# A change to a kernel

A Trainium2 kernel in raw Bass. Each change is traced through the code before it is run; then its result is given, and at the end why.

## The reference

~~~python
import numpy as np
import jax
import jax.numpy as jnp
def _softmax(x, axis=-1):
    return jax.nn.softmax(x, axis=axis)
def _gelu(x):
    return jax.nn.gelu(x, approximate=True)
def _silu(x):
    return jax.nn.silu(x)
def _sigmoid(x):
    return jax.nn.sigmoid(x)
def _layernorm(x, axis=-1, eps=1e-05):
    m = jnp.mean(x, axis=axis, keepdims=True)
    v = jnp.var(x, axis=axis, keepdims=True)
    return (x - m) / jnp.sqrt(v + eps)
def _scatter_add(tgt, idx, src, axis=0):
    return tgt.at[idx].add(src)
def _segment_sum(src, seg, n):
    return jax.ops.segment_sum(src, seg, n)
kernel_name = 'mk_gnn_ffn_d1_gnn_r8_8d9202'
def setup_inputs(seed: int=0):
    np.random.seed(seed)
    _w = jnp.asarray
    def _rec_inputs():
        import jax
        import jax.numpy as jnp
        _gk = jax.random.key(seed)
        x = -0.0002117 + 1 * jax.random.normal(jax.random.fold_in(_gk, 1), (6250, 256), jnp.float32)
        _s = jax.random.randint(jax.random.fold_in(_gk, 2), (100000,), 0, 6250, jnp.int32)
        _d = jax.random.randint(jax.random.fold_in(_gk, 3), (100000,), 0, 6250, jnp.int32)
        _loop = jnp.arange(6250, dtype=jnp.int32)
        src = jnp.concatenate([_s, _d, _loop])
        dst = jnp.concatenate([_d, _s, _loop])
        _o = jnp.argsort(dst, stable=True)
        src = src[_o]
        dst = dst[_o]
        return (x, src, dst)
    x, src, dst = _rec_inputs()
    def _L0_gnn_setup():
        import jax, jax.numpy as jnp
        import numpy as np
        key = jax.random.key(seed)
        k0, k1, k2 = jax.random.split(key, 3)
        N, E, C_IN, C_HID = (12500, 200000, 256, 256)
        x = jax.random.normal(k0, (N, C_IN), dtype=jnp.float32)
        edge_index = jax.random.randint(k1, (2, E), 0, N, dtype=jnp.int64)
        W = jax.random.normal(k2, (C_IN, C_HID), dtype=jnp.float32) / np.sqrt(C_IN).astype(np.float32)
        b = jnp.zeros((C_HID,), dtype=jnp.float32)
        prelu_a = jnp.full((C_HID,), 0.25, dtype=jnp.float32)
        return {'x': x, 'edge_index': edge_index, 'k_centers': 7, 'W': W, 'b': b, 'prelu_a': prelu_a}
    _L0_gnn_all = _L0_gnn_setup()
    _L0_gnn_in = {k: v for k, v in _L0_gnn_all.items() if k in ('W', 'b', 'prelu_a')}
    del _L0_gnn_all
    def _L0_ffn_setup():
        import math
        import jax, jax.numpy as jnp
        import numpy as np
        CAPACITY_FACTOR = 1.25
        TOP_K = 2
        LN_EPS = 1e-05
        def _layer_norm(x, gamma, beta):
            mu = jnp.mean(x, axis=-1, keepdims=True)
            var = jnp.var(x, axis=-1, keepdims=True)
            return (x - mu) * jax.lax.rsqrt(var + LN_EPS) * gamma + beta
        key = jax.random.key(seed)
        ks = jax.random.split(key, 4)
        B, S, D, F, E = (8, 512, 256, 512, 8)
        x = jax.random.normal(ks[0], (B, S, D), dtype=jnp.float32)
        Wr = jax.random.normal(ks[1], (D, E), dtype=jnp.float32) / np.sqrt(D)
        br = jnp.zeros((E,), jnp.float32)
        W1 = jax.random.normal(ks[2], (E, D, F), dtype=jnp.float32) / np.sqrt(D)
        b1 = jnp.zeros((E, F), jnp.float32)
        W2 = jax.random.normal(ks[3], (E, F, D), dtype=jnp.float32) / np.sqrt(F)
        b2 = jnp.zeros((E, D), jnp.float32)
        gamma = jnp.ones((D,), jnp.float32)
        beta = jnp.zeros((D,), jnp.float32)
        return {'x': x, 'Wr': Wr, 'br': br, 'W1': W1, 'b1': b1, 'W2': W2, 'b2': b2, 'gamma': gamma, 'beta': beta}
    _L0_ffn_all = _L0_ffn_setup()
    _L0_ffn_in = {k: v for k, v in _L0_ffn_all.items() if k in ('Wr', 'br', 'W1', 'b1', 'W2', 'b2', 'gamma', 'beta')}
    del _L0_ffn_all
    return {'x': x, 'src': src, 'dst': dst, 'L0_gnn_W': _L0_gnn_in['W'], 'L0_gnn_b': _L0_gnn_in['b'], 'L0_gnn_prelu_a': _L0_gnn_in['prelu_a'], 'L0_ffn_Wr': _L0_ffn_in['Wr'], 'L0_ffn_br': _L0_ffn_in['br'], 'L0_ffn_W1': _L0_ffn_in['W1'], 'L0_ffn_b1': _L0_ffn_in['b1'], 'L0_ffn_W2': _L0_ffn_in['W2'], 'L0_ffn_b2': _L0_ffn_in['b2'], 'L0_ffn_gamma': _L0_ffn_in['gamma'], 'L0_ffn_beta': _L0_ffn_in['beta']}
def reference(x, src, dst, L0_gnn_W, L0_gnn_b, L0_gnn_prelu_a, L0_ffn_Wr, L0_ffn_br, L0_ffn_W1, L0_ffn_b1, L0_ffn_W2, L0_ffn_b2, L0_ffn_gamma, L0_ffn_beta):
    import jax
    import jax.numpy as jnp
    def _L0_gnn_ref(x, edge_index, k_centers, W, b, prelu_a):
        import jax, jax.numpy as jnp
        import numpy as np
        N = x.shape[0]
        loop = jnp.arange(N, dtype=edge_index.dtype)
        src = jnp.concatenate([edge_index[0], loop])
        dst = jnp.concatenate([edge_index[1], loop])
        deg = jax.ops.segment_sum(jnp.ones_like(dst, dtype=x.dtype), dst, num_segments=N)
        dinv = jnp.where(deg > 0, jax.lax.rsqrt(deg), jnp.zeros_like(deg))
        norm = dinv[src] * dinv[dst]
        h = x @ W
        out = jax.ops.segment_sum(h[src] * norm[:, None], dst, num_segments=N) + b
        return jnp.where(out > 0, out, prelu_a * out)
    def _L0_ffn_ref(x, Wr, br, W1, b1, W2, b2, gamma, beta):
        import math
        import jax, jax.numpy as jnp
        import numpy as np
        CAPACITY_FACTOR = 1.25
        TOP_K = 2
        LN_EPS = 1e-05
        def _layer_norm(x, gamma, beta):
            mu = jnp.mean(x, axis=-1, keepdims=True)
            var = jnp.var(x, axis=-1, keepdims=True)
            return (x - mu) * jax.lax.rsqrt(var + LN_EPS) * gamma + beta
        B, S, D = x.shape
        E = Wr.shape[1]
        N = B * S
        K = TOP_K
        logits = jnp.mean(x, axis=1) @ Wr + br
        routing_weights = jax.nn.softmax(logits, axis=-1)
        capacity = float(math.ceil(N * CAPACITY_FACTOR / E))
        expected_loads = routing_weights.sum(axis=0) * (N / B)
        scale = jnp.where(expected_loads > capacity, capacity / expected_loads, 1.0)
        routing_weights = jax.nn.softmax(routing_weights * scale, axis=-1)
        rw_tok = jnp.broadcast_to(routing_weights[:, None, :], (B, S, E)).reshape(N, E)
        top_w, top_i = jax.lax.top_k(rw_tok, K)
        top_w = jax.nn.softmax(top_w, axis=-1)
        xf = x.reshape(N, D)
        h = jax.nn.gelu(jnp.einsum('nd,edf->enf', xf, W1) + b1[:, None, :], approximate=False)
        y = jnp.einsum('enf,efd->end', h, W2) + b2[:, None, :]
        w_dense = jnp.zeros((N, E), x.dtype).at[jnp.arange(N)[:, None], top_i].add(top_w)
        out = jnp.einsum('ne,end->nd', w_dense, y).reshape(B, S, D)
        out = _layer_norm(out + x, gamma, beta)
        return out
    edge_index = jnp.stack([src, dst])
    x = x + _L0_gnn_ref(_layernorm(x, axis=-1), edge_index, 7, L0_gnn_W, L0_gnn_b, L0_gnn_prelu_a)
    x = x + _L0_ffn_ref(_layernorm(x, axis=-1)[None], L0_ffn_Wr, L0_ffn_br, L0_ffn_W1, L0_ffn_b1, L0_ffn_W2, L0_ffn_b2, L0_ffn_gamma, L0_ffn_beta)[0]
    return x
_drawn_inputs = setup_inputs
def setup_inputs(seed=0):
    import zlib
    import numpy as np
    out = dict(_drawn_inputs(seed))
    spreads = {'L0_gnn_b': (0.0, 0.1),
     'L0_gnn_prelu_a': (0.25, 0.6),
     'L0_ffn_br': (0.0, 0.1),
     'L0_ffn_b1': (0.0, 0.373),
     'L0_ffn_b2': (0.0, 0.1),
     'L0_ffn_gamma': (1.0, 0.2),
     'L0_ffn_beta': (0.0, 0.1)}
    factors = {'L0_ffn_Wr': 8.0}
    for name, (base, spread) in spreads.items():
        noise = np.random.default_rng([zlib.crc32(name.encode()), seed]).standard_normal(out[name].shape)
        drawn = base * np.exp(spread * noise) if base else spread * noise
        out[name] = jnp.asarray(drawn.astype(out[name].dtype))
    for name, factor in factors.items():
        out[name] = (out[name] * factor).astype(out[name].dtype)
    return out
~~~

## The kernel

This version passes the check below. Parts that the changes do not touch are left out, as marked.

~~~python
from contextlib import ExitStack
import concourse.bass as bass
from concourse import mybir
ALU = mybir.AluOpType
ACT = mybir.ActivationFunctionType
AXX = mybir.AxisListType.X
F32 = mybir.dt.float32
F32R = mybir.dt.float32r
BF16 = mybir.dt.bfloat16
I32 = mybir.dt.int32
U32 = mybir.dt.uint32
ds = bass.ds
P = 128
LN_EPS = 1e-5
CAPACITY_FACTOR = 1.25
TOP_K = 2
# ... lines 17 to 27 stand in the diff
def edge_columns(E):
    assert RANGE % (2 * SC) == 0
    return -(-(-(-E // P)) // RANGE) * RANGE
def padded_edges(E):
    return P * edge_columns(E) + max(P * U, edge_columns(E))
def gnn_ffn_kernel(nc, a, out, E):
    x, src, dst, pairs = a["x"], a["src"], a["dst"], a["pairs"]
    N, D = out.shape
    NX, _, F = a["W1"].shape
    T = -(-N // P)
    REST = N - (T - 1) * P
    KD, KF = D // P, F // P
    COLS = edge_columns(E)
    EDGES = P * COLS
    KEYS = GN * T
    SHIFT = 9
    THIRD = (1 << SHIFT) // CPG + 1
    assert all(r // CPG == r * THIRD >> SHIFT for r in range(ROWS))
    MID = KEYS // 2
# ... lines 47 to 54 stand in the diff
    BIG = float(EDGES)
# ... lines 56 to 65 stand in the diff
    with ExitStack() as ctx:
        def sb(name, shape, dt=F32):
            return ctx.enter_context(nc.sbuf_tensor(name, shape, dt))
        def sem(name):
            return ctx.enter_context(nc.semaphore(name))
# ... lines 71 to 73 left out
        iota_src = sb("iota_src", [P, P, SC], BF16)
        iota_key = sb("iota_key", [P, KEYS, SG], BF16)
        order = sb("order", [ROWS, ROWS], BF16)
        ones = sb("ones", [P, P])
        zero = sb("zero", [P, P])
        dinv = sb("dinv", [P, T])
# ... lines 80 to 82 left out
        slope_bc = sb("slope_bc", [P, D])
        gamma_bc = sb("gamma_bc", [P, D])
        beta_bc = sb("beta_bc", [P, D])
# ... lines 86 to 104 stand in the diff
        hot_key = sb("hot_key", [P, 2, WIN_AT[CPG]], BF16)
        raw = sb("raw", [ROWS, 2, P, 2], I32)
        blk_i = sb("blk_i", [ROWS, P], I32)
        wide = sb("wide", [ROWS, P])
        place_row = sb("place_row", [ROWS, P], BF16)
# ... lines 110 to 115 stand in the diff
        mean = sb("mean", [P, T])
        sd = sb("sd", [P, T])
        rstd = sb("rstd", [P, T])
# ... lines 119 to 121 left out
        x1 = sb("x1", [P, 2, D])
        zst = sb("zst", [P, 2, D])
# ... lines 124 to 133 left out
        WORD = 4
        TAB_AT = nc.sbuf_usable_end - (T * 2 * D + 2 * P * T) * WORD
        TAB_AT -= TAB_AT % 64
        ADJ_AT = TAB_AT + T * 2 * D * WORD
        REGION_END = ADJ_AT + 2 * P * T * WORD
        assert nc.sbuf_base <= TAB_AT, (nc.sbuf_base, TAB_AT)
        def tenants(at, end=REGION_END):
            place_at = [at]
            def take(name, shape, dt=F32):
                size = 2 if dt == BF16 else WORD
                for n in shape[1:]:
                    size *= n
                t = nc.alloc_sbuf_tensor_at(name, shape, dt, offset=place_at[0])
                place_at[0] += -(-size // 64) * 64
                assert place_at[0] <= end
                return t
            return take
# ... lines 151 to 167 stand in the diff
        dst_gen = room("dst_gen", [P, COLS], I32)
        hit = room("hit", [P, T, NRANGE])
        cand = room("cand", [P, T, NRANGE])
# ... lines 171 to 180 left out
        room = tenants(TAB_AT)
# ... lines 182 to 197 left out
        banks = [ctx.enter_context(nc.psum_tensor(f"bank{i}", [P, 512], F32)) for i in range(8)]
        h_ps, turn_ps, deg = banks[0:2], banks[2:4], banks[4]
        cum_ps, off_ps, flag_ps = banks[5], banks[6], banks[7]
        adj_ps, acc, zsum, rt_ps = banks[0:SG], banks[4:6], banks[6], banks[7]
# ... lines 202 to 206 left out
        consts = sem("consts")
# ... lines 208 to 211 left out
        dve_pro = sem("dve_pro")
        sd_made = sem("sd_made")
        xn_ready = sem("xn_ready")
# ... lines 215 to 224 stand in the diff
        starts_out = sem("starts_out")
        starts_in = sem("starts_in")
        hi_made = sem("hi_made")
        lo_made = sem("lo_made")
# ... lines 229 to 277 left out
        y_made = sem("y_made")
        norm = sem("norm")
        pow_ready = sem("pow_ready")
# ... lines 281 to 298 stand in the diff
        def hold(eng, semaphore, value):
            eng.wait_ge(semaphore, value)
            eng.sem_inc(held, 1)
        def tile(buf, t):
# ... lines 303 to 309 stand in the diff
                    eng.value_load(table[0:1, 2, ds(d, 1)], min_val=0, max_val=MAXB * T))
        def x1_group(g, n):
            return x1_dram[ds(g * (GT * P), n * P), :].rearrange("(t p) d -> p t d", p=P)
        @block.sync
        def _(sp):
            sp.sem_inc(res_free, 2)
            sp.dma_start(dst_all[:, 0:COLS], dst[0:EDGES].rearrange("(p c) -> p c", p=P)).then_inc(edges_in, 16)
            with nc.allow_non_contiguous_dma(reason="the edge after each partition's last, once"):
                sp.dma_start(dst_all[:, COLS:COLS + 1], dst[COLS:COLS + EDGES].rearrange("(p c) -> p c", p=P)[:, 0:1]).then_inc(edges_in, 16)
# ... lines 319 to 330 left out
            with sp.If(is_dense(sp)):
                def load_edges(d, k):
                    hold(sp, raw_free, d + 1)
                    for g in range(GROUPS):
                        e = nc.s_assert_within(sp.value_load(starts_row[0:1, ds(d * GROUPS + g, 1)]), 0, EDGES,
                                               skip_runtime_bounds_check_because="counts of edges sum to at most all of them")
                        sp.dma_start(raw[g * CPG:(g + 1) * CPG, k, :, :].rearrange("j p s -> j (p s)"),
                                     pairs[ds(e, P * CPG), :].rearrange("(j p) s -> j (p s)", j=CPG)).then_inc(raw_in[k], 16)
                with sp.Fori(0, T // 2) as i:
                    load_edges(i * 2, 0)
# ... lines 341 to 347 stand in the diff
                with sp.Fori(0, T) as d:
                    start, n, first = block_edges(sp, d)
                    with sp.Fori(0, n) as j:
                        b = first + j
                        at = nc.s_assert_within(start + j * BATCH, 0, EDGES, skip_runtime_bounds_check_because="a block's last batch starts before its last edge")
                        def edges(t, lo, hi):
                            return t[ds(at, BATCH)].rearrange("(p u) -> p u", u=U)[:, lo:hi]
                        for h, (lo, hi) in enumerate(PARTS):
                            sp.wait_ge(slot_free, b * U + hi)
                            sp.dma_start(src_ix[h][:, :], edges(src, lo, hi)).then_inc(src_in[h], 16)
# ... lines 358 to 370 left out
            def store(t, kk, n):
                sp.wait_ge(done, t * 2 + (2 * GT * 2 + 2))
                sp.dma_start(out[ds(t * P, n), :], res[0:n, kk, :]).then_inc(res_stored, 16)
                sp.wait_ge(res_stored, t * 16 + 16)
                sp.sem_inc(res_free, 1)
            with sp.Fori(0, T // 2) as i:
                for k in range(2):
                    store(i * 2 + k, k, P)
            store(T - 1, 0, REST)
        @block.gpsimd
        def _(pool):
# ... lines 382 to 387 stand in the diff
                                          (row_i[:, :], [[0, 1]], 0, THIRD)):
# ... lines 389 to 395 stand in the diff
                            pattern=[[1, T]], channel_multiplier=-1).then_inc(consts, 1)
            for j in range(CPG):
# ... lines 398 to 404 stand in the diff
            def load_tile(d, k):
                g.dma_start(xin[:, k, :], x[ds(d * P, P), :]).then_inc(tile_in[k], 16)
            pool.sem_inc(low_biased, 1)
            pool.sem_inc(zsum_done, 2)
            g.memset(zacc[:, :], 0.0).then_inc(zacc_clear, 1)
            pool.wait_ge(zacc_clear, 1)
            def add_bias(d):
                hold(pool, low_kept, d + 3)
                pool.wait_ge(epi, d * EPI + (EPI + 1))
                g.tensor_tensor(low_b[:, :], low[:, :], bias_bc[:, :], ALU.add).then_inc(low_biased, 1)
# ... lines 415 to 424 left out
            with pool.If(is_dense(pool)):
                def ends(d, k, turn, ahead=True):
# ... lines 427 to 438 left out
                with pool.Fori(0, T // 2 - 1) as i:
                    ends(i * 2 + 1, 1, i)
                    ends(i * 2 + 2, 0, i + 1)
                ends(T - 2, 1, T // 2 - 1, False)
# ... lines 443 to 449 stand in the diff
                pool.wait_ge(h_stored, 16)
                def gathers(d, nodes):
                    load_tile(d, 0)
                    _, n, first = block_edges(pool, d)
                    with pool.Fori(0, n) as j:
                        b = first + j
                        for h, (lo, hi) in enumerate(PARTS):
# ... lines 457 to 503 left out
        def _(dve):
            v = nc.vector
            pro = [0]
            def step(ins):
                pro[0] += 1
                ins.then_inc(dve_pro, 1)
            def settled():
                dve.wait_ge(dve_pro, pro[0])
            dve.sem_inc(raw_free, 2)
            dve.sem_inc(epi, 2 * EPI)
            dve.sem_inc(dst_free, 1)
            dve.sem_inc(onehot_ready, U)
            dve.sem_inc(zl_kept, KD)
            dve.sem_inc(gl_made, 2)
# ... lines 518 to 549 stand in the diff
                    step(v.bn_stats(stats[:, t, :], xs[:, t, :]))
                settled()
                for t in range(lo, hi):
# ... lines 553 to 595 stand in the diff
                dve.wait_ge(epi, e)
                dve.wait_ge(acc_ready, d + 1)
                dve.wait_ge(low_biased, d + 2)
                v.scalar_tensor_tensor(out=agg[:, :], in0=acc[k][:, 0:D], scalar=dinv[:, ds(d, 1)], in1=low_b[:, :],
                                       op0=ALU.mult, op1=ALU.add).then_inc(epi, 1)
                dve.wait_ge(epi, e + 1)
                v.scalar_tensor_tensor(out=neg[:, :], in0=agg[:, :], scalar=0.0, in1=slope_bc[:, :], op0=ALU.min, op1=ALU.mult).then_inc(epi, 1)
                dve.wait_ge(epi, e + 2)
                v.scalar_tensor_tensor(out=agg[:, :], in0=agg[:, :], scalar=0.0, in1=neg[:, :], op0=ALU.max, op1=ALU.add).then_inc(epi, 1)
# ... lines 605 to 621 left out
            with dve.If(is_dense(dve)):
# ... lines 623 to 633 left out
                def hot_step(b, k, s):
                    kk = s % 2
# ... lines 636 to 641 left out
                    for j, (lo, hi) in enumerate(WIN):
                        at = j * GROUPS + s * SG
# ... lines 644 to 838 left out
            split_g(NG - 1, 1, GT * P)
            split_z(NG, 0, P)
            output(NG - 2, 0, GT)
            split_g(NG, 0, P)
            output(NG - 1, 1, GT)
            output(NG, 0, 1)
# ... lines 845 to 851 stand in the diff
            act.sem_inc(g_made, 8)
            act.wait_ge(consts, N_CONSTS)
            act.wait_ge(dve_pro, STATS)
            s.activation(sd[:, :], mv[:, :, 1], ACT.Sqrt, bias=eps[:, :]).then_inc(sd_made, 1)
            act.wait_ge(dve_pro, RSTD)
            def normalise(t, k):
                act.wait_ge(xn_turned, t + 1)
                s.activation(xn[:, k, :], tile(xs, t), ACT.Identity, scale=rstd[:, ds(t, 1)], bias=shift[:, ds(t, 1)]).then_inc(xn_ready, 1)
            def keep_xnT(t, k):
                act.wait_ge(xn_turned, t + 3)
# ... lines 862 to 871 stand in the diff
                keep_h(i * 2, 0)
                normalise(i * 2 + 3, 1)
# ... lines 874 to 876 left out
            keep_xnT(T - 2, 1)
            keep_h(T - 3, 0)
# ... lines 879 to 894 stand in the diff
                s.activation(low[:, :], acc[k][:, D:2 * D], ACT.Copy, scale=dinv[:, ds(d, 1)]).then_inc(low_kept, 1)
            def deviation(d):
                act.wait_ge(epi, d * EPI + (2 * EPI + 6))
                s.copy(mean[:, ds(d, 1)], mvb[:, 0:1]).then_inc(sd2_made, 1)
                s.activation(sd[:, 0:1], mvb[:, 1:2], ACT.Sqrt, bias=eps[:, :]).then_inc(sd2_made, 1)
            with act.If(is_dense(act)):
                def keep_edges(b, k):
                    act.wait_ge(edges_turned, b + 2)
                    s.copy(turned[:, k, :, :].rearrange("p v r -> p (v r)"), edge_ps).then_inc(turned_kept, 1)
                def keep_counts(b, k, s_):
                    for j in range(SG):
                        act.wait_ge(bank_ready, b * (STEPS * SG) + (s_ * SG + j + 1 + 2 * SG))
                        at = (s_ * SG + j) * KEYS
# ... lines 908 to 948 left out
            def gelus(g, k, n, tiles):
                for c in tiles:
# ... lines 951 to 953 left out
                    bias = b1e[:, c // KF, c % KF:c % KF + 1]
# ... lines 955 to 978 left out
        def _(pe):
            mm = nc.tensor.matmul
            pe.sem_inc(xn_turned, 2)
            pe.sem_inc(counted, 2)
            pe.sem_inc(bank_ready, 2 * SG)
            pe.sem_inc(slot_free, U)
            pe.sem_inc(edges_turned, 1)
# ... lines 986 to 997 stand in the diff
                    last = nc.tensor.transpose(turn_ps[k][:, q * P:(q + 1) * P], xn[:, k, q * P:(q + 1) * P], ident[:, :])
# ... lines 999 to 1034 stand in the diff
                    pe.wait_ge(decoded, b * 4 + 5)
                    if not first:
                        pe.wait_ge(turned_kept, b)
                    for i, row in enumerate((place_row, key_row)):
                        last = mm(edge_ps[:, i * ROWS:(i + 1) * ROWS], row[:, :], order[:, :], start=True, stop=True)
                    last.then_inc(edges_turned, 1)
                def count_edges(b, s):
                    kk = s % 2
# ... lines 1043 to 1051 stand in the diff
                    for q in range(lo, hi):
                        last = mm(acc[k][:, :], nodes[:, :, q], tab[:, q, :], start=False, stop=True, skip_group_check=True)
                    if hi == T:
                        last.then_inc(acc_ready, 1)
                cuts = [T * s // STEPS for s in range(STEPS + 1)]
                def window(d, k, following, after):
                    for s in range(STEPS):
# ... lines 1059 to 1077 left out
            with pe.Else():
                pe.wait_ge(g_pro, G_LIM)
                for k in range(2):
                    last = nc.tensor.transpose(lim_ps[k][0:T, 0:P], lim[:, k, :], ident[:, :])
                last.then_inc(lim_turned, 1)
                pe.wait_ge(g_pro, G_SPAN)
                for k, (col, mat) in enumerate(((0, ident), (3, ident), (3, before))):
                    last = mm(table_ps[k], span[:, col:col + 1], mat[0:T, 0:T], start=True, stop=True)
# ... lines 1086 to 1101 left out
            for q in range(KD):
                last = mm(zsum[:, q:q + 1], zacc[:, q * P:(q + 1) * P], ones[:, 0:1], start=True, stop=True)
            last.then_inc(zsum_ready, 1)
            pe.wait_ge(rt, 1)
            for q in range(KD):
                last = mm(rt_ps[0:1, 0:NX], zmean[:, q:q + 1], Wr[:, q, :], start=(q == 0), stop=(q == KD - 1))
            last.then_inc(rt_pe, 1)
            def turn_z(g, k, n):
# ... lines 1110 to 1112 left out
                for m in range(n):
                    for q in range(KD):
                        last = nc.tensor.transpose(zt_ps[q][:, m * P:(m + 1) * P], zf[:, k, m, q * P:(q + 1) * P], ident[:, :])
                last.then_inc(z_turned, 1)
            def hidden(g, k, n):
                pe.wait_ge(zl_kept, g * KD + 2 * KD)
                for e in range(TOP_K):
                    for f in range(KF):
# ... lines 1121 to 1123 left out
                        for i, (w, z, q) in enumerate(terms):
                            last = mm(h1_ps[c % 4][:, 0:n], w[:, e, q, f * P:(f + 1) * P], z[:, k, q, 0:n],
# ... lines 1126 to 1183 left out
~~~

## The check

Each version is built for the chip and then run in the instruction-level simulator with its race detector on. The run must end, and the outputs must be finite and agree with the reference within bounds. A version can fail by a data race, a semaphore race, a deadlock, NaN or inf, wrong values, a read of memory that it has not written, or a refusal by the build. The simulator fills memory that was never written with NaN and refuses most reads of bytes that still belong to an earlier tile. The race detector takes semaphore waits and drains, with what follows from them, as order. Queue order serves between TensorE's matmuls and transposes, except in the row-tile case below; on another engine it does not order a compute instruction's write after an earlier compute instruction's read, whatever the distance. It also counts as data races, when nothing orders them, two engines on one PSUM bank and 32-partition quadrant, reads included; two matmuls from different row tiles of one tiling mode into one bank and quadrant; and two Pool instructions in which different Q7 cores both read or both write the same 16 partitions, the cores being counted from each operand's start partition. A wait on an engine's compute instruction covers its earlier compute instructions. Most reads of SBUF or PSUM bytes last written under another tensor's name are refused, padding included.

## Change 1, to the kernel above

~~~diff
--- before.py
+++ after.py
@@ -17,11 +17,14 @@
 GN = 8
 GROUPS = P // GN
 CPG = 3
-WINDOWS = ((0, 6), (0, 8), (5, 8))
+WINDOWS = ((0, 6), (2, 8), (5, 8))
 ROWS = GROUPS * CPG
 STEPS = 4
 SG = GROUPS // STEPS
 SC = SG * CPG
+SEGS = 2
+ROUNDS = 4
+RUNS = 8 * ROUNDS
 U = 9
 PARTS = ((0, 3), (3, 6), (6, 9))
 RANGE = 48
@@ -47,8 +50,10 @@
     WIN = [(lo * T, hi * T) for lo, hi in WINDOWS]
     WIN_AT = [sum(hi - lo for lo, hi in WIN[:j]) * SG for j in range(CPG + 1)]
     HSTEPS = COLS // SC
-    H_MAIN = 4 * (T // 2)
-    H_FIRST = HSTEPS - H_MAIN
+    SEG = COLS // SEGS
+    POS_BITS = SEG.bit_length()
+    LOW_BITS = 6
+    RSTEPS = -(-SEGS * RUNS // (2 * SC)) * 2
     NRANGE = COLS // RANGE
     BATCH = P * U
     MAXB = -(-EDGES // BATCH) + 1
@@ -56,10 +61,11 @@
     CAP = float(-(-N * CAPACITY_FACTOR // NX))
     GT = 3
     NG = (T - 1) // GT
-    SPLIT = 7
     CF = TOP_K * KF
-    assert T % 2 == 1 and T % SPLIT == 0 and T == NG * GT + 1 and NG % 2 == 0
-    assert H_FIRST > 0 and H_FIRST % 2 == 0 and STEPS % 2 == 0 and KEYS <= 512 and MID <= 256 and WIN[1] == (0, KEYS)
+    assert T % 2 == 1 and T == NG * GT + 1 and NG % 2 == 0
+    assert T * P << POS_BITS < 1 << 24 and COLS % SEGS == 0 and SEG < 1 << (LOW_BITS + 8)
+    assert HSTEPS % 2 == 0 and STEPS % 2 == 0 and KEYS <= 512 and MID <= 256
+    assert WIN[0][0] == 0 and WIN[1][1] == WIN[2][1] == KEYS and WIN[1][0] <= WIN[0][1]
     x1_dram = nc.dram_tensor("x1_dram", (T * P, D), F32, kind="Internal").ap()
     starts_dram = nc.dram_tensor("starts_dram", (T, GROUPS), I32, kind="Internal").ap()
     h_table = nc.dram_tensor("h_table", (T * P, 2 * D), F32, kind="Internal").ap()
@@ -86,19 +92,21 @@
         W = sb("W", [P, KD, D])
         Wr = sb("Wr", [P, KD, NX])
         br = sb("br", [1, NX])
-        below = sb("below", [P, 3 * GROUPS + 1])
+        below = sb("below", [P, 4 * GROUPS + 1])
         before = sb("before", [T, T])
         block_key = sb("block_key", [ROWS, T])
         row_i = sb("row_i", [ROWS, 1], I32)
         row_key = sb("row_key", [ROWS, 1])
         first_key = sb("first_key", [ROWS, T])
         unsorted = sb("unsorted", [P, 1])
+        overfull = sb("overfull", [P, SEGS])
         deg_sb = sb("deg_sb", [P, T])
-        cum = sb("cum", [T, 3 * GROUPS + 1])
+        cum = sb("cum", [T, 4 * GROUPS + 1])
         total = sb("total", [T, GROUPS])
-        width = sb("width", [T, 4, GROUPS])
-        lost = sb("lost", [T, 3])
+        width = sb("width", [T, 5, GROUPS])
+        lost = sb("lost", [T, 4])
         starts = sb("starts", [T, GROUPS], I32)
+        runs_flag = sb("runs_flag", [1, 1], I32)
         flag = sb("flag", [1, 1], I32)
         starts_row = sb("starts_row", [1, T * GROUPS], I32)
         hot_src = sb("hot_src", [P, 2, P, SC], BF16)
@@ -110,6 +118,7 @@
         key_row = sb("key_row", [ROWS, P], BF16)
         hot_win = [[hot_key[:, k, WIN_AT[j]:WIN_AT[j + 1]].rearrange("p (n c) -> p n c", c=SG) for j in range(CPG)] for k in range(2)]
         hot_blk = [hot_key[:, k, 0:T * SC].rearrange("p (n c) -> p n c", c=SC) for k in range(2)]
+        hot_run = [hot_key[:, k, 0:3 * T * SC].rearrange("p (v n c) -> p v n c", v=3, c=SC) for k in range(2)]
         turned = sb("turned", [P, 2, 2, ROWS], BF16)
         mv = sb("mv", [P, T, 2])
         mvb = sb("mvb", [P, 2])
@@ -151,17 +160,23 @@
         tab = tenants(TAB_AT)("tab", [P, T, 2 * D], F32R)
         room = tenants(ADJ_AT)
         adj = [room(f"adj{k}", [P, P * T], F32R) for k in range(2)]
+        xs = tenants(ADJ_AT)("xs", [P, T, D])
         room = tenants(TAB_AT, ADJ_AT)
-        xs = room("xs", [P, T, D])
-        xn = room("xn", [P, 2, D])
-        xnT = room("xnT", [P, 2, D])
         dst_all = room("dst_all", [P, COLS + 1], I32)
+        falls = room("falls", [P, COLS])
+        ends = room("ends", [P, COLS])
+        position = room("position", [P, COLS])
+        mark = [room(f"mark{i}", [P, COLS]) for i in range(2)]
+        runs = room("runs", [P, SEGS, RUNS + 1])
+        runs_i = room("runs_i", [P, SEGS, RUNS + 1], I32)
+        run_pos = room("run_pos", [P, SEGS, RUNS + 1], I32)
+        run_int = [room(f"run_int{i}", [P, SEGS, RUNS], I32) for i in range(6)]
+        run_val = room("run_val", [P, 4, RSTEPS * SC], BF16)
         low_i = room("low_i", [P, COLS], I32)
         high_i = room("high_i", [P, COLS], I32)
         low7 = room("low7", [P, COLS], BF16)
         high = room("high", [P, COLS], BF16)
-        falls = room("falls", [P, COLS])
-        hs = tenants(ADJ_AT)("hs", [P, T, D])
+        xn, xnT = x1, zst
         room = tenants(ADJ_AT)
         rows = room("rows", [P, U, 2 * D])
         onehot = room("onehot", [P, U, P])
@@ -215,10 +230,13 @@
         xn_turned = sem("xn_turned")
         xnT_ready = sem("xnT_ready")
         h_made = sem("h_made")
-        h_kept = sem("h_kept")
         ones_ready = sem("ones_ready")
         counted = sem("counted")
         deg_ready = sem("deg_ready")
+        runs_checked = sem("runs_checked")
+        runs_flag_ready = sem("runs_flag_ready")
+        run_hit = sem("run_hit")
+        gen_hist = sem("gen_hist")
         cum_made = sem("cum_made")
         off_made = sem("off_made")
         flag_ready = sem("flag_ready")
@@ -281,18 +299,19 @@
         done = sem("done")
         res_stored = sem("res_stored")
         res_free = sem("res_free")
-        N_CONSTS = 18 + CPG
+        N_CONSTS = 20 + CPG
         N_WEIGHTS = 16 * 7
         EPI = 8
         NORM = 4
         PREP = 2
         ROUTE_IX, ROUTE_W, ROUTE_W1, ROUTE_END = 18, 23, 25, 31
-        SORTED = 8
-        STATS = SORTED + 2 * T
+        MARKS = 9
+        FOUND = MARKS + SEGS * (2 * ROUNDS - 1) + 2
+        STATS = FOUND + 12 + 2 * T
         RSTD = STATS + 2
-        DEG = RSTD + 1
+        DEG = RSTD + 2
         DINV = DEG + 1
-        CUM = DINV + 9
+        CUM = DINV + 11
         STARTS = CUM + 1
         G_LIM, G_SPAN = 9, 15
         block = ctx.enter_context(nc.Block())
@@ -303,7 +322,10 @@
             return buf[:, ds(t, 1), :].rearrange("p o d -> p (o d)")
         def is_dense(eng):
             eng.wait_ge(flag_ready, 1)
-            return eng.value_load(flag[0:1, 0:1], min_val=0, max_val=EDGES + 3 * T * GROUPS) == 0
+            return eng.value_load(flag[0:1, 0:1], min_val=0, max_val=EDGES + 4 * T * GROUPS) == 0
+        def by_runs(eng):
+            eng.wait_ge(runs_flag_ready, 1)
+            return eng.value_load(runs_flag[0:1, 0:1], min_val=0, max_val=EDGES + P * SEGS) == 0
         def block_edges(eng, d):
             return (eng.value_load(table[0:1, 0, ds(d, 1)], min_val=0, max_val=EDGES),
                     eng.value_load(table[0:1, 1, ds(d, 1)], min_val=1, max_val=MAXB),
@@ -341,7 +363,7 @@
                     load_edges(i * 2 + 1, 1)
                 load_edges(T - 1, 0)
             with sp.Else():
-                sp.wait_ge(lo_made, T)
+                sp.wait_ge(lo_made, T + 2)
                 sp.dma_start(dst_gen[:, :], dst[0:EDGES].rearrange("(p c) -> p c", p=P)).then_inc(g_dst_in, 16)
                 sp.dma_start(h_table.rearrange("(t p) d -> p t d", p=P), tab[:, :, :].bitcast(F32)).then_inc(h_stored, 16)
                 sp.wait_ge(table_ready, 1)
@@ -382,6 +404,7 @@
             g = nc.gpsimd
             pool.sem_inc(x1_out, 2)
             for buf, pattern, base, m in ((iota[:, :], [[1, P]], 0, 0),
+                                          (position[:, :], [[0, SEGS], [1, SEG]], 1, 0),
                                           (iota_src[:, :, :], [[1, P], [0, SC]], 0, 0),
                                           (iota_key[:, :, :], [[1, KEYS], [0, SG]], -MID, 0),
                                           (block_key[:, :], [[-P * T, T]], 0, 0),
@@ -389,7 +412,7 @@
                 g.iota(buf, pattern, base=base, channel_multiplier=m, allow_small_or_imprecise_dtypes=True).then_inc(consts, 1)
             for buf, value in ((ident, 0.0), (order, 0.0), (ones, 1.0), (zero, 0.0), (before, 1.0), (below, 1.0), (eps, LN_EPS), (neg_half, -0.5)):
                 g.memset(buf[:, :], value).then_inc(consts, 1)
-            pool.wait_ge(consts, N_CONSTS - 5 - CPG)
+            pool.wait_ge(consts, N_CONSTS - 6 - CPG)
             g.affine_select(out=ident[:, :], in_=ident[:, :], compare_op=ALU.not_equal, fill=1.0, base=0,
                             pattern=[[-1, P]], channel_multiplier=1).then_inc(consts, 1)
             g.affine_select(out=before[:, :], in_=before[:, :], compare_op=ALU.is_gt, fill=0.0, base=0,
@@ -398,7 +421,7 @@
                 cols = order[:, j * GROUPS:(j + 1) * GROUPS]
                 g.affine_select(out=cols, in_=cols, compare_op=ALU.not_equal, fill=1.0, base=-j,
                                 pattern=[[-CPG, GROUPS]], channel_multiplier=1).then_inc(consts, 1)
-            for i, (n, node) in enumerate(((GROUPS + 1, 0), (GROUPS, WINDOWS[2][0]), (GROUPS, WINDOWS[0][1]))):
+            for i, (n, node) in enumerate(((GROUPS + 1, 0), (GROUPS, WINDOWS[2][0]), (GROUPS, WINDOWS[0][1]), (GROUPS, WINDOWS[1][0]))):
                 cols = below[:, i * GROUPS + min(i, 1):i * GROUPS + min(i, 1) + n]
                 g.affine_select(out=cols, in_=cols, compare_op=ALU.is_gt, fill=0.0, base=node,
                                 pattern=[[GN, n]], channel_multiplier=-1).then_inc(consts, 1)
@@ -443,7 +466,7 @@
                 ends(T - 1, 0, T // 2, False)
                 add_z(T - 1, 0, REST)
             with pool.Else():
-                pool.wait_ge(lo_made, T)
+                pool.wait_ge(lo_made, T + 2)
                 for buf, pattern, m in ((gpos, [[RANGE, NRANGE]], COLS), (block_node, [[P, T]], 0), (batch_starts, [[BATCH, MAXB]], 0)):
                     g.iota(buf[:, :], pattern, base=0, channel_multiplier=m, allow_small_or_imprecise_dtypes=True).then_inc(g_consts, 1)
                 pool.wait_ge(table_ready, 1)
@@ -518,32 +541,53 @@
             dve.sem_inc(norm, 2 * NORM)
             dve.sem_inc(done, 4 * GT)
             dve.wait_ge(edges_in, 32)
-            step(v.tensor_scalar(low_i[:, :], dst_all[:, 0:COLS], P - 1, None, ALU.bitwise_and))
-            step(v.tensor_scalar(high_i[:, :], dst_all[:, 0:COLS], P.bit_length() - 1, None, ALU.logical_shift_right))
+            step(v.memset(runs[:, :, :], 0.0))
+            step(v.memset(run_val[:, :, :], 0.0))
+            step(v.tensor_tensor(ends[:, :], dst_all[:, 0:COLS], dst_all[:, 1:COLS + 1], ALU.is_lt))
             step(v.tensor_tensor(falls[:, :], dst_all[:, 0:COLS], dst_all[:, 1:COLS + 1], ALU.is_gt))
             settled()
-            step(v.tensor_copy(low7[:, :], low_i[:, :]))
-            step(v.tensor_copy(high[:, :], high_i[:, :]))
+            step(v.memset(ends[:, :].rearrange("p (s c) -> p s c", s=SEGS)[:, :, SEG - 1:SEG], 1.0))
             step(v.tensor_reduce(unsorted[:, :], falls[:, :], AXX, ALU.add))
-            settled()
             dve.wait_ge(consts, N_CONSTS)
+            step(v.scalar_tensor_tensor(out=mark[1][:, :], in0=dst_all[:, 0:COLS], scalar=float(1 << POS_BITS), in1=position[:, :],
+                                        op0=ALU.mult, op1=ALU.add))
+            settled()
+            step(v.tensor_tensor(mark[0][:, :], mark[1][:, :], ends[:, :], ALU.mult))
+            step(v.tensor_scalar(row_i[:, :], row_i[:, :], SHIFT, None, ALU.logical_shift_right))
+            assert pro[0] == MARKS
+            settled()
+            for r in range(ROUNDS):
+                for i in range(SEGS):
+                    seg = slice(i * SEG, (i + 1) * SEG)
+                    step(v.max(runs[:, i, r * 8:(r + 1) * 8], mark[r % 2][:, seg]))
+                settled()
+                if r < ROUNDS - 1:
+                    for i in range(SEGS):
+                        seg = slice(i * SEG, (i + 1) * SEG)
+                        step(v.match_replace(mark[1 - r % 2][:, seg], runs[:, i, r * 8:(r + 1) * 8], mark[r % 2][:, seg], 0.0))
+                    settled()
+            step(v.tensor_scalar(overfull[:, :], runs[:, :, RUNS - 1], 0.0, None, ALU.is_gt))
+            step(v.tensor_copy(runs_i[:, :, :], runs[:, :, :]))
+            assert pro[0] == FOUND
+            settled()
+            node, count, low_n, high_n, low_c, high_c = (t[:, :, :] for t in run_int)
+            step(v.tensor_scalar(node, runs_i[:, :, 0:RUNS], POS_BITS, None, ALU.logical_shift_right))
+            step(v.tensor_scalar(run_pos[:, :, :], runs_i[:, :, :], (1 << POS_BITS) - 1, None, ALU.bitwise_and))
+            settled()
+            step(v.tensor_tensor(count, run_pos[:, :, 0:RUNS], run_pos[:, :, 1:RUNS + 1], ALU.subtract))
+            step(v.tensor_scalar(low_n, node, P - 1, None, ALU.bitwise_and))
+            step(v.tensor_scalar(high_n, node, P.bit_length() - 1, None, ALU.logical_shift_right))
+            settled()
+            step(v.tensor_scalar(low_c, count, (1 << LOW_BITS) - 1, None, ALU.bitwise_and))
+            step(v.tensor_scalar(row_key[:, :], row_i[:, :], float(-KEYS), float(-MID), ALU.mult, ALU.add))
+            settled()
+            step(v.tensor_tensor(high_c, count, low_c, ALU.subtract))
+            settled()
+            for i, val in enumerate((low_n, high_n, low_c, high_c)):
+                step(v.tensor_copy(run_val[:, i, 0:SEGS * RUNS].rearrange("p (s r) -> p s r", s=SEGS), val))
+            settled()
             v.tensor_copy(ident_r[:, :], ident[:, :]).then_inc(consts, 1)
-            step(v.tensor_scalar(row_i[:, :], row_i[:, :], SHIFT, None, ALU.logical_shift_right))
-            settled()
-            step(v.tensor_scalar(row_key[:, :], row_i[:, :], float(-KEYS), float(-MID), ALU.mult, ALU.add))
-            assert pro[0] == SORTED
-            settled()
             v.tensor_scalar(first_key[:, :], block_key[:, :], row_key[:, :], None, ALU.add).then_inc(decoded, 1)
-            def one_hot(hot, numbers, values):
-                n, c = hot.shape[1], hot.shape[2]
-                return v.tensor_tensor(hot, numbers, values.rearrange("p (o c) -> p o c", o=1).to_broadcast([P, n, c]), ALU.is_equal)
-            def degree_step(c, k):
-                dve.wait_ge(counted, c + 1)
-                one_hot(hot_src[:, k, :, :], iota_src[:, :, :], low7[:, ds(c * SC, SC)]).then_inc(ones_ready, 1)
-                one_hot(hot_blk[k], iota_src[:, 0:T, :], high[:, ds(c * SC, SC)]).then_inc(ones_ready, 1)
-            with dve.Fori(0, H_FIRST // 2) as i:
-                degree_step(i * 2, 0)
-                degree_step(i * 2 + 1, 1)
             for i, (lo, hi) in enumerate(x_parts):
                 dve.wait_ge(x_in[i], 16)
                 for t in range(lo, hi):
@@ -553,43 +597,77 @@
                     step(v.bn_aggr(mv[:, t, :], stats[:, t, :]))
             assert pro[0] == STATS
             settled()
+            dve.wait_ge(runs_checked, 1)
+            v.tensor_copy(runs_flag[:, :], flag_ps[0:1, 8:9]).then_inc(runs_flag_ready, 1)
             dve.wait_ge(sd_made, 1)
             step(v.reciprocal(rstd[:, :], sd[:, :]))
             settled()
             step(v.scalar_tensor_tensor(out=shift[:, :], in0=mv[:, :, 0], scalar=-1.0, in1=rstd[:, :], op0=ALU.mult, op1=ALU.mult))
             assert pro[0] == RSTD
-            with dve.Fori(0, H_MAIN // 2) as i:
-                degree_step(i * 2 + H_FIRST, 0)
-                degree_step(i * 2 + (H_FIRST + 1), 1)
+            def one_hot(hot, numbers, values):
+                n, c = hot.shape[1], hot.shape[2]
+                return v.tensor_tensor(hot, numbers, values.rearrange("p (o c) -> p o c", o=1).to_broadcast([P, n, c]), ALU.is_equal)
+            with dve.If(by_runs(dve)):
+                def run_step(c, k):
+                    cols = ds(c * SC, SC)
+                    dve.wait_ge(counted, c + 1)
+                    one_hot(hot_run[k][:, 2], iota_src[:, 0:T, :], run_val[:, 1, cols]).then_inc(run_hit, 1)
+                    one_hot(hot_src[:, k, :, :], iota_src[:, :, :], run_val[:, 0, cols]).then_inc(ones_ready, 1)
+                    dve.wait_ge(run_hit, c + 1)
+                    for i in range(2):
+                        v.tensor_tensor(hot_run[k][:, i], hot_run[k][:, 2],
+                                        run_val[:, 2 + i, cols].rearrange("p (o c) -> p o c", o=1).to_broadcast([P, T, SC]), ALU.mult).then_inc(ones_ready, 1)
+                with dve.Fori(0, RSTEPS // 2) as i:
+                    run_step(i * 2, 0)
+                    run_step(i * 2 + 1, 1)
+            with dve.Else():
+                def degree_step(c, k):
+                    dve.wait_ge(counted, c + 1)
+                    one_hot(hot_src[:, k, :, :], iota_src[:, :, :], low7[:, ds(c * SC, SC)]).then_inc(ones_ready, 1)
+                    one_hot(hot_blk[k], iota_src[:, 0:T, :], high[:, ds(c * SC, SC)]).then_inc(ones_ready, 1)
+                v.tensor_scalar(low_i[:, :], dst_all[:, 0:COLS], P - 1, None, ALU.bitwise_and).then_inc(gen_hist, 1)
+                v.tensor_scalar(high_i[:, :], dst_all[:, 0:COLS], P.bit_length() - 1, None, ALU.logical_shift_right).then_inc(gen_hist, 1)
+                dve.wait_ge(gen_hist, 2)
+                v.tensor_copy(low7[:, :], low_i[:, :]).then_inc(gen_hist, 1)
+                v.tensor_copy(high[:, :], high_i[:, :]).then_inc(gen_hist, 1)
+                dve.wait_ge(gen_hist, 4)
+                with dve.Fori(0, HSTEPS // 2) as i:
+                    degree_step(i * 2, 0)
+                    degree_step(i * 2 + 1, 1)
             dve.wait_ge(deg_ready, 1)
             step(v.tensor_copy(deg_sb[:, :], deg[:, 0:T]))
+            settled()
+            step(v.tensor_tensor(deg_sb[:, :], deg_sb[:, :], deg[:, T:2 * T], ALU.add))
             assert pro[0] == DEG
             dve.wait_ge(sd_made, 2)
             step(v.reciprocal(dinv[:, :], sd[:, :]))
             assert pro[0] == DINV
             dve.wait_ge(cum_made, 1)
-            step(v.tensor_copy(cum[:, :], cum_ps[0:T, 0:3 * GROUPS + 1]))
+            step(v.tensor_copy(cum[:, :], cum_ps[0:T, 0:4 * GROUPS + 1]))
             settled()
             step(v.tensor_copy(total[:, :], cum[:, GROUPS:GROUPS + 1].to_broadcast([T, GROUPS])))
-            for i, at in enumerate((1, GROUPS + 1, 2 * GROUPS + 1)):
+            for i, at in enumerate((1, GROUPS + 1, 2 * GROUPS + 1, 3 * GROUPS + 1)):
                 step(v.tensor_tensor(width[:, i, :], cum[:, at:at + GROUPS], cum[:, 0:GROUPS], ALU.subtract))
             settled()
-            step(v.scalar_tensor_tensor(out=width[:, 3, :], in0=width[:, 0, :], scalar=float(P), in1=width[:, 2, :], op0=ALU.min, op1=ALU.subtract))
-            settled()
-            for i, (w, most) in enumerate(((0, CPG * P), (1, 2 * P), (3, 0))):
+            step(v.scalar_tensor_tensor(out=width[:, 4, :], in0=width[:, 0, :], scalar=float(P), in1=width[:, 2, :], op0=ALU.min, op1=ALU.subtract))
+            settled()
+            for i, (w, most) in enumerate(((0, CPG * P), (1, 2 * P), (3, P), (4, 0))):
                 step(v.tensor_scalar(width[:, w, :], width[:, w, :], float(most), None, ALU.is_gt, ALU.add, accum_out=lost[:, i:i + 1]))
             assert pro[0] == CUM
             dve.wait_ge(off_made, 1)
             step(v.tensor_tensor(starts[:, :], cum[:, 0:GROUPS], off_ps[0:T, 0:GROUPS], ALU.add))
             assert pro[0] == STARTS
             v.tensor_copy(flag[:, :], flag_ps[0:1, 0:1]).then_inc(flag_ready, 1)
-            with dve.Fori(0, T // SPLIT) as i:
-                for m in range(SPLIT):
-                    t = i * SPLIT + m
-                    dve.wait_ge(hi_made, t + 1)
-                    v.scalar_tensor_tensor(out=tile(tab, t)[:, D:2 * D], in0=tile(hs, t), scalar=dinv[:, ds(t, 1)],
-                                           in1=tile(tab, t)[:, 0:D].bitcast(F32), op0=ALU.mult, op1=ALU.subtract).then_inc(lo_made, 1)
-            dve.wait_ge(lo_made, T)
+            dve.sem_inc(lo_made, 2)
+            def low_part(t, k):
+                dve.wait_ge(hi_made, t + 1)
+                v.scalar_tensor_tensor(out=tile(tab, t)[:, D:2 * D], in0=h_ps[k][:, 0:D], scalar=dinv[:, ds(t, 1)],
+                                       in1=tile(tab, t)[:, 0:D].bitcast(F32), op0=ALU.mult, op1=ALU.subtract).then_inc(lo_made, 1)
+            with dve.Fori(0, T // 2) as i:
+                low_part(i * 2, 0)
+                low_part(i * 2 + 1, 1)
+            low_part(T - 1, 0)
+            dve.wait_ge(lo_made, T + 2)
             dve.wait_ge(weights_in, N_WEIGHTS)
             def x1_sum(d, k, alone):
                 e = d * EPI + 2 * EPI
@@ -845,7 +923,6 @@
         @block.scalar
         def _(act):
             s = nc.scalar
-            act.sem_inc(h_kept, 2)
             act.sem_inc(bank_kept, SG)
             act.sem_inc(low_kept, 2)
             act.sem_inc(zh_kept, KD)
@@ -862,10 +939,13 @@
                 s.copy(xnT[:, k, :], turn_ps[k][:, 0:D]).then_inc(xnT_ready, 1)
             def keep_h(t, k):
                 act.wait_ge(h_made, t + 1)
-                s.copy(tile(hs, t), h_ps[k][:, 0:D]).then_inc(h_kept, 1)
+                s.activation(tile(tab, t)[:, 0:D], h_ps[k][:, 0:D], ACT.Copy, scale=dinv[:, ds(t, 1)]).then_inc(hi_made, 1)
             normalise(0, 0)
             normalise(1, 1)
+            act.wait_ge(dve_pro, DEG)
+            s.activation(sd[:, :], deg_sb[:, :], ACT.Sqrt, bias=ones[:, 0:1]).then_inc(sd_made, 1)
             keep_xnT(0, 0)
+            act.wait_ge(dve_pro, DINV)
             with act.Fori(0, T // 2 - 1) as i:
                 normalise(i * 2 + 2, 0)
                 keep_xnT(i * 2 + 1, 1)
@@ -879,16 +959,7 @@
             keep_xnT(T - 1, 0)
             keep_h(T - 2, 1)
             keep_h(T - 1, 0)
-            act.wait_ge(dve_pro, DEG)
-            s.activation(sd[:, :], deg_sb[:, :], ACT.Sqrt, bias=ones[:, 0:1]).then_inc(sd_made, 1)
-            act.wait_ge(dve_pro, DINV)
-            act.wait_ge(h_kept, T + 2)
-            act.wait_ge(xn_ready, T)
-            with act.Fori(0, T // SPLIT) as i:
-                for m in range(SPLIT):
-                    t = i * SPLIT + m
-                    s.activation(tile(tab, t)[:, 0:D], tile(hs, t), ACT.Copy, scale=dinv[:, ds(t, 1)]).then_inc(hi_made, 1)
-            act.wait_ge(lo_made, T)
+            act.wait_ge(lo_made, T + 2)
             def keep_low(d, k):
                 act.wait_ge(acc_ready, d + 1)
                 act.wait_ge(low_biased, d + 1)
@@ -986,12 +1057,40 @@
             pe.sem_inc(z_turned, 2)
             pe.sem_inc(y_made, 2 * GT)
             pe.wait_ge(consts, N_CONSTS + 1)
-            mm(deg[:, 0:T], zero[:, :], zero[:, 0:T], start=True, stop=True)
-            def count(c, k):
-                pe.wait_ge(ones_ready, c * 2 + 2)
-                for q in range(SC):
-                    last = mm(deg[:, 0:T], hot_src[:, k, :, q], hot_blk[k][:, :, q], start=False, stop=True, skip_group_check=True)
-                last.then_inc(counted, 1)
+            pe.wait_ge(dve_pro, FOUND)
+            for i, col in enumerate([unsorted[:, :]] + [overfull[:, i:i + 1] for i in range(SEGS)]):
+                last = mm(flag_ps[0:1, 8:9], col, ones[:, 0:1], start=(i == 0), stop=(i == SEGS))
+            last.then_inc(runs_checked, 1)
+            mm(deg[:, 0:2 * T], zero[:, :], zero[:, 0:2 * T], start=True, stop=True)
+            with pe.If(by_runs(pe)):
+                def count_runs(c, k):
+                    pe.wait_ge(ones_ready, c * 3 + 3)
+                    rows_ = hot_run[k].rearrange("p v n c -> p (v n) c")
+                    for q in range(SC):
+                        last = mm(deg[:, 0:2 * T], hot_src[:, k, :, q], rows_[:, 0:2 * T, q], start=False, stop=True, skip_group_check=True)
+                    last.then_inc(counted, 1)
+                with pe.Fori(0, RSTEPS // 2) as i:
+                    count_runs(i * 2, 0)
+                    count_runs(i * 2 + 1, 1)
+                pe.wait_ge(counted, RSTEPS + 2)
+            with pe.Else():
+                def count(c, k):
+                    pe.wait_ge(ones_ready, c * 2 + 2)
+                    for q in range(SC):
+                        last = mm(deg[:, 0:T], hot_src[:, k, :, q], hot_blk[k][:, :, q], start=False, stop=True, skip_group_check=True)
+                    last.then_inc(counted, 1)
+                with pe.Fori(0, HSTEPS // 2) as i:
+                    count(i * 2, 0)
+                    count(i * 2 + 1, 1)
+                pe.wait_ge(counted, HSTEPS + 2)
+            pe.sem_inc(deg_ready, 1)
+            pe.wait_ge(dve_pro, DEG)
+            mm(cum_ps[0:T, 0:4 * GROUPS + 1], deg_sb[:, :], below[:, :], start=True, stop=True).then_inc(cum_made, 1)
+            pe.wait_ge(dve_pro, CUM)
+            mm(flag_ps[0:1, 0:1], unsorted[:, :], ones[:, 0:1], start=True, stop=False)
+            for i in range(4):
+                mm(flag_ps[0:1, 0:1], lost[:, i:i + 1], ones[0:T, 0:1], start=False, stop=(i == 3))
+            mm(off_ps[0:T, 0:GROUPS], before[:, :], total[:, :], start=True, stop=True).then_inc(off_made, 1)
             def turn_x(t, k):
                 pe.wait_ge(xn_ready, t + 1)
                 for q in range(KD):
@@ -999,36 +1098,22 @@
                 last.then_inc(xn_turned, 1)
             def make_h(t, k):
                 pe.wait_ge(xnT_ready, t + 1)
-                pe.wait_ge(h_kept, t + 1)
+                pe.wait_ge(lo_made, t + 1)
                 for q in range(KD):
                     last = mm(h_ps[k][:, 0:D], xnT[:, k, q * P:(q + 1) * P], W[:, q, :], start=(q == 0), stop=(q == KD - 1))
                 last.then_inc(h_made, 1)
-            with pe.Fori(0, H_FIRST // 2) as i:
-                count(i * 2, 0)
-                count(i * 2 + 1, 1)
             pe.wait_ge(weights_in, N_WEIGHTS)
             turn_x(0, 0)
             with pe.Fori(0, T // 2) as i:
                 for k in range(2):
                     turn_x(i * 2 + (k + 1), 1 - k)
-                    count(i * 4 + (H_FIRST + 2 * k), 0)
                     make_h(i * 2 + k, k)
-                    count(i * 4 + (H_FIRST + 2 * k + 1), 1)
             make_h(T - 1, 0)
-            pe.wait_ge(counted, HSTEPS + 2)
-            pe.sem_inc(deg_ready, 1)
-            pe.wait_ge(dve_pro, DEG)
-            mm(cum_ps[0:T, 0:3 * GROUPS + 1], deg_sb[:, :], below[:, :], start=True, stop=True).then_inc(cum_made, 1)
-            pe.wait_ge(dve_pro, CUM)
-            mm(flag_ps[0:1, 0:1], unsorted[:, :], ones[:, 0:1], start=True, stop=False)
-            for i in range(3):
-                mm(flag_ps[0:1, 0:1], lost[:, i:i + 1], ones[0:T, 0:1], start=False, stop=(i == 2))
-            mm(off_ps[0:T, 0:GROUPS], before[:, :], total[:, :], start=True, stop=True).then_inc(off_made, 1)
             def add_loop(d, k):
                 pe.wait_ge(low_kept, d + 1)
                 pe.wait_ge(epi, d * EPI + 1)
                 return mm(acc[k][:, :], ident_r[:, :], tile(tab, d), start=True, stop=True)
-            pe.wait_ge(lo_made, T)
+            pe.wait_ge(lo_made, T + 2)
             pe.wait_ge(flag_ready, 1)
             with pe.If(is_dense(pe)):
                 def turn_edges(b, first=False):
@@ -1043,9 +1128,9 @@
                     pe.wait_ge(hot_ready, b * ((1 + CPG) * STEPS) + (1 + CPG) * (s + 1))
                     for g in range(SG):
                         pe.wait_ge(bank_kept, b * (STEPS * SG) + (s * SG + g + 1))
-                        for j in (1, 0, 2):
-                            last = mm(adj_ps[g][:, WIN[j][0]:WIN[j][1]], hot_src[:, kk, :, j * SG + g], hot_win[kk][j][:, :, g],
-                                      start=(j == 1), stop=True, skip_group_check=True)
+                        for j, (lo, hi) in enumerate(WIN):
+                            last = mm(adj_ps[g][:, lo:hi], hot_src[:, kk, :, j * SG + g], hot_win[kk][j][:, :, g],
+                                      start=(j == 0), stop=True, skip_group_check=True)
                         last.then_inc(bank_ready, 1)
                 def add_rows(k, lo, hi):
                     nodes = adj[k][:, :].rearrange("p (n q) -> p n q", q=T)
~~~

### Trace

1. Hunks in order.
- Constants: `WINDOWS[1]` becomes (2, 8); `SEGS`, `ROUNDS`, `RUNS` are added.
- Sizes and asserts: `SEG`, `POS_BITS`, `RSTEPS`; `H_MAIN`, `H_FIRST`, `SPLIT` go.
- SBUF: `below`, `cum`, `width`, `lost` widen; `overfull`, `runs_flag` are new; `hot_run` views `hot_key`.
- Tenants: `xs` moves to `ADJ_AT`; marks, runs and `run_val` enter the `TAB_AT` room; `xn, xnT = x1, zst`; `hs` goes.
- Semaphores: `h_kept` goes; `runs_checked`, `runs_flag_ready`, `run_hit`, `gen_hist` come; step constants change.
- `by_runs` is added; SP and Pool wait for `lo_made` at `T + 2`.
- Pool: `position` iota, a fourth `below` block.
- DVE: run extraction, a degree branch, `low_part` from `h_ps`.
- ACT: `keep_h` writes `tab` directly.
- PE: flag matmuls, counting before turning, window order 0, 1, 2.

2. Sizes. E = 206250, so COLS = 1632, T = 49, KEYS = 392, SG = 4, SC = 12, SEG = 816, POS_BITS = 10. 6272·1024 = 6422528 is below 2^24, HSTEPS = 136 is even, and WIN = (0,294), (98,392), (245,392) satisfies the asserts. RSTEPS = 6, giving 72 columns for 64 runs. `hot_key` shrinks from 3332 to 2940 per half, and `hot_run` needs 3·49·12 = 1764. Fits.

3. Space. The room spans 49·512·4 = 100352 bytes and the printed tensors sum to about 61.9 KB. `xs` takes 50176 bytes, exactly 2·128·49·4, so `place_at[0] <= end` holds with equality. Fixed tensors gain a few hundred bytes while `hot_key` loses 1568. Fits.

4. Pool counts. 6 iotas + 8 memsets = 14 = N_CONSTS − 6 − 3, with N_CONSTS = 23. Selects: 1 + 1 + 3 + 4 = 9, total 23. The fourth `below` block starts at 3·16 + 1 = 49, matching `3 * GROUPS + 1`; width is 65. `position` has 2·816 = 1632 values for 1632 columns, written into a flat view; the element count agrees. The Trainium skill does not say more about iota shapes.

5. DVE step counts. Two memsets, `ends`, `falls` = 4; end-column memset, reduce, mark[1] = 7; mark[0], row_i = 9 = MARKS. Rounds: 4·2 + 3·2 = 14, and `overfull`, `runs_i` make FOUND = 25. Then 2 + 3 + 2 + 1 + 4 = 12, and 98 statistics give STATS. RSTD +2, DEG +2 (copy, add), DINV +1, CUM 1 + 1 + 4 + 1 + 4 = 11. All constants agree.

6. Same-engine hazards in extraction. Are the ping-pong marks ordered? Round 0 reads mark[0], then after `settled()` writes mark[1], whose only earlier reader (step 8) was settled. Round 1 overwrites mark[0] after its readers settled. Round 2 likewise. `low_c` precedes `high_c` with a `settled()` between; `run_val`'s memset is long settled. `row_i` in place is settled before `row_key`, which is settled before `first_key`. Closed.

7. Values. Marks are node·1024 + position (1 to 816) at run ends, exact in fp32. A sorted segment gives a descending list; count = pos[r] − pos[r+1], and the columns after the last run hold 0 (column RUNS by its memset), so the smallest run subtracts 0. Empty entries give count 0. Mean degree is about 33, so roughly 25 runs per segment against 32; if column 31 is positive, `overfull` sends the kernel to the general branch. low_n ≤ 127, low_c < 64 and high_c = 64·m with m ≤ 12 are all exact in bf16. A run cut at a segment or partition edge has its parts summed by the matmul. Duplicate zeros in `match_replace` only replace zero by zero. Pad values are set outside the printed lines; the new assert covers T·P.

8. Degree branch. Trip c = 0: `counted` starts at 2, wait 1 passes; `hot_run[0][:, 2]` raises `run_hit` to 1, `hot_src` adds 1 to `ones_ready`, wait `run_hit` 1, the two products bring `ones_ready` to 3; PE waits 0·3 + 3. Trip 2 waits `counted` 3, which is PE finished with trip 0 and therefore also the DVE products that fed it. Trip 5: PE waits 18, then `counted` reaches 8 = RSTEPS + 2. The moving operand is (v n) merged, 98 columns; the zero matmul covers `deg[:, 0:98]`, setting bits there, so accumulation adds. In the other branch columns 49 to 97 remain zero. The final add has one PSUM operand, legal for VectorE.

9. Flag. PE waits FOUND, writes `flag_ps[0:1, 8:9]` with start on i = 0 and stop on i = 2, then `runs_checked`. DVE copies it and raises `runs_flag_ready`; both engines wait before loading. PE next touches bank 7 after dve_pro CUM, which covers that DVE read. No bank conflict.

10. Deadlock question: ACT waits DEG before `keep_xnT`, PE waits CUM before `turn_x`. ACT's first two `normalise` need only `xn_turned` 2, the initial grant. DEG needs the counts, which need DVE's RSTD phase, fed by `sd_made` 1 from ACT earlier. ACT then gives `sd_made` 2 with no wait on PE; DVE reaches DINV and, with `cum_made`, CUM; PE raises `off_made` and only then turns. `sd` is overwritten after DEG, covering the DVE reciprocal. No cycle.

11. h pipeline. `make_h(0)` waits `lo_made` 1, supplied by `dve.sem_inc(lo_made, 2)` after the flag. ACT reads `h_ps[0]`, `hi_made` 1; DVE `low_part(0)` waits 1 and reads the same bank afterwards; `make_h(2)` waits 3, which is `low_part(0)` complete. Middle tile 24 waits 25 = 2 + 23 completions, tile 22 included. Tile 48 waits 49 = 2 + 47, covering tile 46. Simultaneous readers are on different banks. `keep_h(i*2, 0)` waits `h_made` before ACT may rewrite that `xnT` half; the ACT lines 874 to 876 are left out.

12. Aliases. `tab` overlays `dst_all`, marks and `run_val`: ACT writes it after DINV, and a wait on DVE covers its earlier one-hot reads. `xs` lies under `adj`; ACT, PE, DVE, SP and Pool consumers wait `lo_made` T + 2, after every `normalise`. `x1` and `zst` keep their own names, and their old `xn`/`xnT` readers finish before `lo_made` 51, for which DVE, ACT and PE all wait. `one_hot` is defined before both branches. Bank 4 to 7 reuse follows `flag_ready`.

13. Windows. j = 0 starts and clears the bank's bits, writing 0 to 293. j = 1 covers 98 to 391: it adds up to 293 and, per the Trainium skill's PSUM page, overwrites where bits are clear, 294 to 391. j = 2 adds at 245 to 391. Every column is written. Chunk 1 requires nodes 0 and 1 of a group to hold at most 128 edges; `width[:, 3]` against P checks this, and `width[:, 4]` keeps the earlier check against zero. About 66 edges are expected, so the dense branch stays.

14. Weighing. No fault was followed to a failure. The riskiest new access is two engines reading `h_ps[k]` with PE refilling it, closed by `dve.wait_ge(hi_made, t + 1)` and `pe.wait_ge(lo_made, t + 1)`. The residue is builder acceptance of the flat two-dimension iota and of mixed-dtype operands, and the left-out lines. The forecast is a pass.

Verdict before the run: it passes the check (chance of passing: 80 in 100).

### Result

The version passed the check.

## Why change 1 passed

A near version gave wrong values:

~~~text
output 0 (6250, 256): relative error 5.688e-02 (under 2e-2 is asked for); farthest at (3123, 205): 5.816901683807373 for 7.554507255554199
~~~

From that version to this one:

~~~diff
--- before.py
+++ after.py
@@ -1129,11 +1129,7 @@
                     for g in range(SG):
                         pe.wait_ge(bank_kept, b * (STEPS * SG) + (s * SG + g + 1))
-                        done_to = 0
                         for j, (lo, hi) in enumerate(WIN):
-                            for a_, b_ in ((max(lo, done_to), hi), (lo, min(hi, done_to))):
-                                if a_ < b_:
-                                    last = mm(adj_ps[g][:, a_:b_], hot_src[:, kk, :, j * SG + g], hot_win[kk][j][:, a_ - lo:b_ - lo, g],
-                                              start=(a_ >= done_to), stop=True, skip_group_check=True)
-                            done_to = max(done_to, hi)
+                            last = mm(adj_ps[g][:, lo:hi], hot_src[:, kk, :, j * SG + g], hot_win[kk][j][:, :, g],
+                                      start=(j == 0), stop=True, skip_group_check=True)
                         last.then_inc(bank_ready, 1)
                 def add_rows(k, lo, hi):
~~~

The easiest place to break is the counting bank. With 49 tiles the windows are columns 0–293, 98–391 and 245–391, and no window covers the whole bank. The printed loop sets `start=(j == 0)`, so only the first matmul clears the bank's written bits. Window 1 then adds at 98–293 and overwrites at 294–391, where the bits are clear. Window 2 adds.

The near version split window 1. Its fresh part, 294–391, came first with `start=(a_ >= done_to)` true. Its overlap part, 98–293, followed with start false. The PSUM page gives the rule: a `first_mm` matmul clears bits over the whole 2 KiB bank in the quadrants written, whichever columns it names. So the second start cleared the bits under window 0's sums, and the overlap part overwrote 98–293 instead of adding. Window 0's edges for nodes 2 to 5 of each group were lost there. Finite wrong values follow, as in "relative error 5.688e-02". The message names no matmul, but the arithmetic and the differing lines agree.

The earlier kernel issued window 1 first, as `(0, 8)` with `start=(j == 1)`, and started only once. The new bound, at most 128 edges in nodes 0 and 1, is tested by `width[:, 3]` against `P`; otherwise the general branch runs.

The trace in hindsight. The forecast was right. Step 13 decided it: one start, at `j == 0`, then adding where bits are set and overwriting where they are clear. Step 14 ranked the `h_ps[k]` refill above the window order, where the near version failed. Steps 7 (pad values) and 11 (part of the ACT loop) rested on left-out lines. The result settles step 14's doubts about the two-dimension `position` iota and mixed-dtype operands for this build and simulator; a chip was not run.

To carry over. When accumulating windows in one PSUM bank are resized or split, replay the issue order and, while sums there are still open, allow the start flag only on the first matmul, since a later start, even on disjoint columns, makes the next non-start matmul on them overwrite open sums in the same quadrants.
